# Reordering of the batch-0 start-up: row-bias matmuls, late modulations and v_aug constants across PE and DVE

A Trainium2 kernel in raw Bass, reviewed for correctness before it was run.

## The reference

~~~python
import numpy as np
import jax
import jax.numpy as jnp
def _softmax(x, axis=-1):
    return jax.nn.softmax(x, axis=axis)
def _gelu(x):
    return jax.nn.gelu(x, approximate=True)
def _silu(x):
    return jax.nn.silu(x)
def _sigmoid(x):
    return jax.nn.sigmoid(x)
def _layernorm(x, axis=-1, eps=1e-05):
    m = jnp.mean(x, axis=axis, keepdims=True)
    v = jnp.var(x, axis=axis, keepdims=True)
    return (x - m) / jnp.sqrt(v + eps)
def _scatter_add(tgt, idx, src, axis=0):
    return tgt.at[idx].add(src)
def _segment_sum(src, seg, n):
    return jax.ops.segment_sum(src, seg, n)
kernel_name = 'mk_adaln_d1_jaxref_r4_6a21e9'
def setup_inputs(seed: int=0):
    np.random.seed(seed)
    _w = jnp.asarray
    def _L0_attn_setup():
        import jax, jax.numpy as jnp
        import numpy as np
        H = 16
        D = 256
        def _split_heads(t):
            b, s, _ = t.shape
            return t.reshape(b, s, H, D // H).transpose(0, 2, 1, 3)
        key = jax.random.key(seed)
        ks = jax.random.split(key, 9)
        s = 1.0 / np.sqrt(D).astype(np.float32)
        return {'x': jax.random.normal(ks[0], (2, 512, D), dtype=jnp.float32), 'wq': jax.random.normal(ks[1], (D, D), dtype=jnp.float32) * s, 'bq': jax.random.normal(ks[2], (D,), dtype=jnp.float32) * s, 'wk': jax.random.normal(ks[3], (D, D), dtype=jnp.float32) * s, 'bk': jax.random.normal(ks[4], (D,), dtype=jnp.float32) * s, 'wv': jax.random.normal(ks[5], (D, D), dtype=jnp.float32) * s, 'bv': jax.random.normal(ks[6], (D,), dtype=jnp.float32) * s, 'wo': jax.random.normal(ks[7], (D, D), dtype=jnp.float32) * s, 'bo': jax.random.normal(ks[8], (D,), dtype=jnp.float32) * s}
    _L0_attn_in = _L0_attn_setup()
    def _L0_ffn_setup():
        import jax, jax.numpy as jnp
        import numpy as np
        H_DIM, E_DIM = (256, 128)
        N_SHARED, N_ROUTED, TOP_K = (2, 16, 4)
        B, S = (4, 512)
        key = jax.random.key(seed)
        ks = jax.random.split(key, 6)
        sc = 1.0 / np.sqrt(H_DIM)
        ec = 1.0 / np.sqrt(E_DIM)
        return {'x': jax.random.normal(ks[0], (B, S, H_DIM), dtype=jnp.float32), 'shared_up': jax.random.uniform(ks[1], (N_SHARED, E_DIM, H_DIM), jnp.float32, -sc, sc), 'shared_down': jax.random.uniform(ks[2], (N_SHARED, H_DIM, E_DIM), jnp.float32, -ec, ec), 'routed_up': jax.random.uniform(ks[3], (N_ROUTED, E_DIM, H_DIM), jnp.float32, -sc, sc), 'routed_down': jax.random.uniform(ks[4], (N_ROUTED, H_DIM, E_DIM), jnp.float32, -ec, ec), 'router_w': jax.random.uniform(ks[5], (N_ROUTED, H_DIM), jnp.float32, -sc, sc)}
    _L0_ffn_in = _L0_ffn_setup()
    _L0_c = _w((lambda *s: np.random.randn(*s).astype(np.float32) * 0.05)(8, 256))
    _L0_wmod = _w((lambda *s: np.random.randn(*s).astype(np.float32) * 0.05)(256, 6 * 256) * 256 ** (-0.5))
    _d = {'L0_attn_x': _L0_attn_in['x'], 'L0_attn_wq': _L0_attn_in['wq'], 'L0_attn_bq': _L0_attn_in['bq'], 'L0_attn_wk': _L0_attn_in['wk'], 'L0_attn_bk': _L0_attn_in['bk'], 'L0_attn_wv': _L0_attn_in['wv'], 'L0_attn_bv': _L0_attn_in['bv'], 'L0_attn_wo': _L0_attn_in['wo'], 'L0_attn_bo': _L0_attn_in['bo'], 'L0_ffn_shared_up': _L0_ffn_in['shared_up'], 'L0_ffn_shared_down': _L0_ffn_in['shared_down'], 'L0_ffn_routed_up': _L0_ffn_in['routed_up'], 'L0_ffn_routed_down': _L0_ffn_in['routed_down'], 'L0_ffn_router_w': _L0_ffn_in['router_w'], 'L0_c': _L0_c, 'L0_wmod': _L0_wmod}
    _x0 = _d['L0_attn_x']
    _d['L0_attn_x'] = jax.random.normal(jax.random.fold_in(jax.random.key(seed), 1), (8, 512, 256), dtype=_x0.dtype)
    del _x0
    return _d
def reference(L0_attn_x, L0_attn_wq, L0_attn_bq, L0_attn_wk, L0_attn_bk, L0_attn_wv, L0_attn_bv, L0_attn_wo, L0_attn_bo, L0_ffn_shared_up, L0_ffn_shared_down, L0_ffn_routed_up, L0_ffn_routed_down, L0_ffn_router_w, L0_c, L0_wmod):
    def _L0_attn_ref(x, wq, bq, wk, bk, wv, bv, wo, bo):
        import jax, jax.numpy as jnp
        import numpy as np
        H = 16
        D = 256
        def _split_heads(t):
            b, s, _ = t.shape
            return t.reshape(b, s, H, D // H).transpose(0, 2, 1, 3)
        q = _split_heads(x @ wq + bq)
        k = _split_heads(x @ wk + bk)
        v = _split_heads(x @ wv + bv)
        scale = 1.0 / jnp.sqrt(jnp.asarray(q.shape[-1], q.dtype))
        attn = jnp.einsum('bhqd,bhkd->bhqk', q, k) * scale
        attn = jax.nn.softmax(attn, axis=-1)
        o = jnp.einsum('bhqk,bhkd->bhqd', attn, v)
        b, h, s, d = o.shape
        o = o.transpose(0, 2, 1, 3).reshape(b, s, h * d)
        return o @ wo + bo
    def _L0_ffn_ref(x, shared_up, shared_down, routed_up, routed_down, router_w):
        import jax, jax.numpy as jnp
        import numpy as np
        H_DIM, E_DIM = (256, 128)
        N_SHARED, N_ROUTED, TOP_K = (2, 16, 4)
        B, S = (4, 512)
        b, s, h = x.shape
        xt = x.reshape(-1, h)
        up_s = jnp.einsum('th,seh->tse', xt, shared_up)
        shared = jnp.einsum('tse,she->th', jax.nn.gelu(up_s, approximate=False), shared_down)
        probs = jax.nn.softmax(xt @ router_w.T, axis=-1)
        topk_p, topk_i = jax.lax.top_k(probs, TOP_K)
        gate = jnp.zeros_like(probs).at[jnp.arange(xt.shape[0])[:, None], topk_i].add(topk_p)
        up_r = jnp.einsum('th,reh->tre', xt, routed_up)
        act = jax.nn.gelu(up_r, approximate=False) * gate[:, :, None]
        routed = jnp.einsum('tre,rhe->th', act, routed_down)
        return (shared + routed).reshape(b, s, h)
    x = L0_attn_x
    mod = (_silu(L0_c) @ L0_wmod).reshape(L0_c.shape[0], 6, 1, -1)
    sa, ca, ga, sb, cb, gb = (mod[:, 0], mod[:, 1], mod[:, 2], mod[:, 3], mod[:, 4], mod[:, 5])
    ga = (2 * (ga >= 0) - 1) * jnp.maximum(jnp.abs(ga), 0.25)
    gb = (2 * (gb >= 0) - 1) * jnp.maximum(jnp.abs(gb), 0.25)
    h = _layernorm(x, axis=-1) * (1 + ca) + sa
    x = x + ga * _L0_attn_ref(h, L0_attn_wq, L0_attn_bq, L0_attn_wk, L0_attn_bk, L0_attn_wv, L0_attn_bv, L0_attn_wo, L0_attn_bo)
    h = _layernorm(x, axis=-1) * (1 + cb) + sb
    x = x + gb * _L0_ffn_ref(h, L0_ffn_shared_up, L0_ffn_shared_down, L0_ffn_routed_up, L0_ffn_routed_down, L0_ffn_router_w)
    return x
_drawn_inputs = setup_inputs
def setup_inputs(seed=0):
    import zlib
    import numpy as np
    out = dict(_drawn_inputs(seed))
    spreads = {}
    factors = {'L0_attn_bq': 21.761,
     'L0_attn_bk': 64.0,
     'L0_attn_bv': 3.455,
     'L0_attn_bo': 3.776,
     'L0_ffn_routed_up': 5.216,
     'L0_ffn_routed_down': 4.897,
     'L0_ffn_router_w': 5.544}
    for name, (base, spread) in spreads.items():
        noise = np.random.default_rng([zlib.crc32(name.encode()), seed]).standard_normal(out[name].shape)
        drawn = base * np.exp(spread * noise) if base else spread * noise
        out[name] = jnp.asarray(drawn.astype(out[name].dtype))
    for name, factor in factors.items():
        out[name] = (out[name] * factor).astype(out[name].dtype)
    return out
~~~

## The kernel before

This version failed with a data race:

~~~text
PsumBankConflict: PSUM bank conflict (core 0): PE WRITE(down_bank0) and the earlier DVE READ(down_bank0) both use PSUM bank 6, partitions 0-31, and nothing orders them: the earlier instruction is DVE instruction #25 and engine PE is only synchronized with DVE instructions through #23. Two engines may not access one 2048-byte PSUM bank within the same 32-partition quadrant at the same time, reads included and whether or not their bytes overlap (here partitions 0-127 on DVE and 0-127 on PE): the bank is one single-ported RAM per partition and the hardware does not arbitrate. On trn2 the NEFF runs to completion and NRT reports TRAINIUM_NC_ERROR_TYPE_PSUM_COLLISION (NRT_EXEC_COMPLETED_WITH_ERR, code 1004), a colliding read can return corrupted data and a colliding Activation or DVE write is mostly dropped; measured for every pairing of a PE write, an Activation read or write and a DVE read or write in one block, clean across quadrants and across banks. Order the two with a semaphore wait, or put them on different banks. (neuron-cc's scheduler fences such pairs, in a pass concourse does not run; Tile serializes the accesses to each PSUM bank.)
[cut]
~~~

Parts that the change does not touch are left out, as marked.

~~~python
import concourse.bass as bass
from concourse import mybir
from contextlib import ExitStack
F32 = mybir.dt.float32
F16 = mybir.dt.float16
U32 = mybir.dt.uint32
I32 = mybir.dt.int32
ALU = mybir.AluOpType
ACT = mybir.ActivationFunctionType
AX = mybir.AxisListType
B, S, D = 8, 512, 256
H, DH = 16, 16
E, NSH, NEX = 128, 2, 18
NR, TOPK = NEX - NSH, 4
P = 128
TT = S // P
DC = D // P
G, GH = 4, 4
U = GH * TT
NGELU = 3
VW = DH + 1
NW, WL = 8, 2 * DC * NEX * E // 8
NST = 3
VROW = 2 * -(-(H * VW + P // 4 - VW) // 2)
EPS = 1e-5
SCALE = DH ** -0.5
MINGATE = 0.25
SETS = [0, 5, 10, 14, 18]
SETLEN = 5
NG = B * G
V_KINDS = ("max", "maxT", "oT", "wo", "v", "logit", "gateT")
R_KINDS = ("warm", "first", "exp", "onT", "h1T", "qk", "h2T", "up")
AUG = (16 * 14, 16 * 12)
SKIPPED = {"qk": 2}
F_KINDS = ("first", "onT", "h1T", "qk", "h2T")
NV, NRB = 3, 3
WARM = 2
PER = {"max": 64, "maxT": 4, "exp": 64, "oT": 4, "onT": 2, "wo": 2, "v": 2, "logit": 1, "gateT": 1,
       "h1T": 2, "first": 8, "qk": 4, "h2T": 2, "up": NEX, "pv": 16, "down": NEX * TT}
FIRST, LIGHT = -1, 6
BESIDE = {
# ... lines 42 to 55 left out
MOVED = {("qk", 2, 1): (1, 6), ("qk", 3, 1): (1, 11), ("qk_out", 2, 1): (1, 7), ("qk_out", 3, 1): (1, 12),
         ("qk_in", 2, 1): (1, 14), ("qk_in", 3, 1): (1, 15)}
HEAD = [("x_pre", 0, 1), ("h1T", 0, 0), ("h1T", 1, 0), ("late", 0, 0), ("first", 0, 0), ("first", 1, 0), ("first", 2, 0), ("first", 3, 0)]
EARLY = {("first", 4): 4, ("first", 5): 5, ("first", 6): 8, ("first", 7): 9,
# ... lines 60 to 62 left out
SPLITS = [(0, 3), (0, 7), (0, 11), (2, 11), (3, 9)]
LEAD = {"light": (12, 2, 8), "full": (0, 0, 2)}
EVEN = [1 + 2 * k for k in range(8)]
FULL = {"max": EVEN, "exp": [k + .5 for k in EVEN], "down": [.5 + 3.2 * k for k in range(5)], "up": [16.5 + k for k in range(5)],
        "gated": [17.6, 18.6, 19.6, 20.6, 24.1], "hi": [17.61, 18.61, 19.61, 20.61, 24.11], "turn": [18], "early": [24, 26, 27, 28],
        "pv": [24.5, 25.5, 26.5, 27.5], "ahead": [25.4, 26.4, 27.4, 28.4], "oraw": [28.9]}
LIGHTLY = {**FULL, "max": [1, 3, 5, 7, 9, 11, 13, 15], "turn": [3]}
AFTER = {**FULL, "down": [1 + 4.4 * k for k in range(5)], "up": [3 + 4.4 * k for k in range(5)],
         "gated": [7.4 + 4.4 * k for k in range(5)], "hi": [7.41 + 4.4 * k for k in range(5)]}
TURN_BY_SCALAR = (0, 1)
PLACES = [dict(FULL), dict(FULL), dict(FULL), dict(FULL), LIGHTLY, AFTER]
# ... lines 74 to 86 left out
def slot(g, put):
# ... lines 88 to 118 left out
    if 0 <= g < NG:
        for kc in range(TT):
            put(at["pv"][kc], ("pv", g % G * TT + kc, g // G))
        put(at["oraw"][0], ("oraw", g % G, g // G))
def plan():
# ... lines 124 to 140 left out
PLAN = plan()
# ... lines 142 to 168 left out
RINGS, LAST_LENT, F_RING = rings()
# ... lines 170 to 174 left out
def block_kernel(nc, x, c_t, wmod, wqkvo, bqk_in, bv, bo, w_up, w_down, router, out):
    q_d = nc.dram_tensor("q_parts", (2, DC, P, S), F16, kind="Internal").ap()
    k_d = nc.dram_tensor("k_parts", (2, DC, P, S), F16, kind="Internal").ap()
    gmod_d = nc.dram_tensor("gate_mods", (B, 2 * D), F32, kind="Internal").ap()
    gate_d = nc.dram_tensor("gates_by_expert", (NR, S), F32, kind="Internal").ap()
    ctx = ExitStack()
    with ctx:
        def sb(name, shape, dt=F32):
            return ctx.enter_context(nc.sbuf_tensor(name, shape, dt))
        def sem(name):
            return ctx.enter_context(nc.semaphore(name))
# ... lines 186 to 192 left out
        wd = [sb(f"down_{n}", [P, NEX, D], F16) for n in ("hi", "lo")]
        bqk = sb("bqk", [P, 4])
        bv_all = sb("bv_all", [P, D])
        bo_all = sb("bo_all", [P, D])
# ... lines 197 to 207 left out
        k_aug = [sb(f"k_aug{n}", [P, H // 2, S], F16) for n in range(2)]
        v_aug = [sb(f"v_aug{b}", [P, TT, VROW]) for b in range(2)]
        neg_max = sb("neg_max", [P, TT, P], F16)
        probs = sb("probs", [P, U, S])
# ... lines 212 to 231 left out
        w_st = gates[:, :, :].rearrange("p a n -> p (a n)")[:, 0:NST * WL].rearrange("p (k n) -> p k n", k=NST)
        ident_wide = probs[:, 10, :]
        wide = [gelu[:, 0:2, :].rearrange("p a n -> p (a n)").bitcast(F16).rearrange("p (k n) -> p k n", k=4), act[1][:, 0:4, :]]
        pick = probs[:, 14, 0:12].rearrange("p (k w) -> p k w", w=2)
# ... lines 236 to 241 left out
        VB = [ctx.enter_context(nc.psum_tensor(f"vector_bank{n}", [P, S], F32)) for n in range(NV)]
        RB = [ctx.enter_context(nc.psum_tensor(f"scalar_bank{n}", [P, S], F32)) for n in range(NRB)]
        DB = [ctx.enter_context(nc.psum_tensor(f"down_bank{n}", [P, S], F32)) for n in range(2)]
# ... lines 245 to 258 left out
        s_w4, s_mod_in = [sem("wqk_loaded"), sem("wvo_loaded")], [sem("mod0_loaded"), sem("mod1_loaded")]
        s_small, s_w4hi = sem("biases_loaded"), sem("w4_hi")
        s_w4s, s_silu, s_setup_mm, s_setup_v = sem("w4_split"), sem("silu_steps"), sem("mods_made"), sem("setup_vector")
        s_gm_st = sem("mods_stored")
        s_wst = [sem(f"expert_weights_staged{n}") for n in range(NST)]
        s_whi, s_wlo = sem("expert_weights_hi"), sem("expert_weights_lo")
        s_ct, s_mod0 = sem("c_loaded"), sem("first_mods_made")
        s_xpre, s_xpost = sem("x_pre_loaded"), sem("x_post_loaded")
        s_ga, s_gb = sem("ga_loaded"), sem("gb_loaded")
# ... lines 268 to 279 left out
        s_fin, s_sum, s_out = sem("experts_times_gb"), sem("experts_added"), sem("out_stored")
        s_wide = sem("first_weights_spread")
        s_pick, s_pickT = sem("row_choices"), sem("biases_by_row")
        s_aug0, s_aug1 = sem("first_score_operand_constants"), sem("other_operand_constants")
        block = ctx.enter_context(nc.Block())
        def bank(item):
            return (RB + DB[1:] if item[0] in R_KINDS else VB + DB[:1])[RINGS[item][0]]
        def wait_taken(eng, user):
            if user:
# ... lines 289 to 302 left out
        def _(sp):
# ... lines 304 to 313 left out
            for m in range(2):
                sp.dma_start(w4_st[:, 4 * m:4 * m + 4, :],
                             wqkvo[2 * m:2 * m + 2].rearrange("w (c p) n -> p (w c) n", c=DC)).then_inc(s_w4[m], 16)
            sp.dma_start(bqk[:], bqk_in).then_inc(s_small, 16)
            sp.dma_start(bv_all[:], bv.partition_broadcast(P)).then_inc(s_small, 16)
            sp.dma_start(bo_all[:], bo.partition_broadcast(P)).then_inc(s_small, 16)
            sp.dma_start(wr_st, router.rearrange("(c p) n -> p c n", c=DC)).then_inc(s_small, 16)
            sp.dma_start(wmod_st[:, :, 2 * D:6 * D], mods[:, :, 2 * D:6 * D]).then_inc(s_mod_in[1], 16)
            for n in range(NST):
                stage(n)
            for kind, n, b in PLAN:
# ... lines 325 to 338 left out
                elif kind == "qk_in":
                    m, t = divmod(n, 2)
                    if n == (2 if b == 0 else 0) and b < 2:
                        sp.wait_ge(s_aug0, 2)
                        sp.wait_ge(s_aug1, 2 + 2 * TT)
                    wait(sp, s_qkst[t], 64, b, 32 * m)
                    wait(sp, made["exp"], 64, b - 1, 0)
# ... lines 346 to 351 left out
                elif kind == "no_max":
                    if b < 2:
                        sp.wait_ge(s_aug0, 2)
                        sp.wait_ge(s_aug1, 2 + 2 * TT)
                    wait(sp, made["exp"], 64, b - 1, 0)
                    for odd in range(2):
# ... lines 358 to 392 left out
        def _(pool):
# ... lines 394 to 409 left out
            power(0, mv[0], rstd[0], s_ln1, s_rs1)
            pool.memset(q_aug[1][:].bitcast(U32), 0).then_inc(s_aug1, 1)
            pool.memset(k_aug[1][:].bitcast(U32), 0x3C003C00).then_inc(s_aug1, 1)
            def lo_part(kind, n, b, hi, lo, s_lo):
                wait(pool, taken[kind], PER[kind], b, n + 1 - SKIPPED.get(kind, 0))
                pool.tensor_tensor(lo, f_ring[:, F_RING[kind, n, b][0], :], hi, ALU.subtract).then_inc(s_lo, 1)
            for item in PLAN:
# ... lines 417 to 435 left out
                elif kind == "first":
                    pair, w = divmod(n, 2)
                    wait(pool, taken[kind], PER[kind], b, n + 1)
                    pool.tensor_tensor((q_aug, k_aug)[w][0][:, pair, :], f_ring[:, F_RING[item][0], :], act[0][:, n % SETLEN, :],
                                       ALU.add).then_inc(s_first, 1)
                elif kind == "qk":
# ... lines 442 to 463 left out
        def _(scalar):
            scalar.wait_ge(s_ct, 16)
            scalar.activation(silu_t, ct_st, ACT.Exp, scale=-1.0).then_inc(s_silu, 1)
            for m in range(2):
# ... lines 468 to 470 left out
                if m == 0:
                    for k in range(4):
                        scalar.activation(four_times(wide[0][:, k, :]), first_heads(w4_st[:, k, :]), ACT.Copy).then_inc(s_wide, 1)
            def split_out(item, src, hi, func, **how):
                f = f_ring[:, F_RING[item][0], :]
# ... lines 476 to 478 left out
            for item in PLAN:
# ... lines 480 to 495 left out
                elif kind == "maxT" and by_scalar(item):
                    wait(scalar, made["maxT"], 4, b, n + 1)
                    for j in range(GH):
                        at = 32 + 64 * (j % 2)
                        ins = scalar.activation(q_aug[b % 2][at:at + 1, 2 * n + j // 2, :],
                                                bank(item)[:].bitcast(F16)[32 * j:32 * j + 1, 0:S], ACT.Copy)
                    ins.then_inc(taken["maxT"], 1)
                if kind not in R_KINDS or kind == "warm":
                    continue
                src = bank(item)
                wait(scalar, made[kind], PER[kind], b, n + 1 - SKIPPED.get(kind, 0))
                if kind == "exp":
                    g, kc = n // U, n % U // GH
                    if b == 0 and n == 9:
                        scalar.wait_ge(s_setup_v, 8)
                        scalar.wait_ge(s_gm_st, 16)
                    if n % GH == 0:
                        wait(scalar, made["pv"], G * TT, b, (g - 1) * TT + kc + 1)
                    scalar.activation(probs[:, n % U, :], src[:], ACT.Exp, scale=SCALE).then_inc(taken[kind], 1)
                elif kind == "h1T":
                    if n == 0:
                        if b == 0:
                            scalar.wait_ge(s_mod0, 2)
                        wait(scalar, made["v"], 2, b, 0)
                    split_out(item, src[:], h1[0][:, n, :], ACT.Identity, bias=mods[:, b, n:n + 1], scale=mods[:, b, 2 + n:3 + n])
                elif kind == "first":
                    pair, w = divmod(n, 2)
                    if n == 0:
                        scalar.wait_ge(s_pick, 10)
                    wait(scalar, s_first, 0, 0, n + 1 - SETLEN)
                    scalar.activation(act[0][:, n % SETLEN, :], src[:], ACT.Identity, bias=shift[:, 0, pair, w:w + 1], scale=pick[:, 4, w:w + 1])
                    wait_f(scalar, item)
                    scalar.activation(f_ring[:, F_RING[item][0], :], src[:], ACT.Identity, bias=shift[:, 1, pair, w:w + 1],
                                      scale=pick[:, 5, w:w + 1]).then_inc(taken[kind], 1)
                elif kind == "qk":
                    if b > 0:
                        wait(scalar, s_qkst[n % 2], 64, b, 32 * (n // 2) - 32)
                    split_out(item, src[:], qk[0][:, n % 2, :], ACT.Identity, bias=bqk[:, n % 2 * 2 + n // 2:n % 2 * 2 + n // 2 + 1])
                elif kind == "onT":
                    wait(scalar, made["up"], NEX, b - 1, 0)
# ... lines 536 to 540 left out
                            scalar.wait_ge(s_setup_v, 2)
                        wait(scalar, made["wo"], 2, b, 2)
                    split_out(item, src[:], z[0][:, n, :], ACT.Identity, bias=mods[:, b, 4 + n:5 + n], scale=mods[:, b, 6 + n:7 + n])
                elif kind == "up":
                    wait(scalar, s_elo, NEX, b, n - NGELU + 1)
                    if n < NSH:
                        wait(scalar, made["down"], NEX * TT, b, (n + 1 - SETLEN) * TT)
                        scalar.activation(act[0][:, act_slot(b, n), :], src[:], ACT.Gelu).then_inc(s_ehi, 1)
                    scalar.activation(gelu[:, n % NGELU, :], src[:], ACT.Gelu).then_inc(taken[kind], 1)
        @block.vector
        def _(dve):
            def ln_stats(src, st, m, s_ln, b, ready, per, k):
                wait(dve, ready, per, b, k)
                for t in range(TT):
                    dve.bn_stats(st[:, t, 0:6], src[:, t, :]).then_inc(s_ln, 1)
                for t in range(TT):
                    wait(dve, s_ln, 12, b, t + 1)
                    dve.bn_aggr(m[:, t, :], st[:, t, 0:6]).then_inc(s_ln, 1)
            def ln_rows(dst, src, m, r, s_ln, s_rs, b):
                wait(dve, s_rs, 2, b, 2)
                for t in range(TT):
                    dve.tensor_scalar(dst[:, t, :], src[:, t, :], m[:, t, 0:1], r[:, t:t + 1],
                                      ALU.subtract, ALU.mult).then_inc(s_ln, 1)
            dve.wait_ge(s_const, 6)
            dve.tensor_copy(four_times(ident_wide), ident[:].rearrange("p (h d) -> p h d", d=DH).unsqueeze(2).broadcast_to([P, 8, 4, DH])
                            ).then_inc(s_wide, 1)
            dve.tensor_reduce(pick[:, 0:4, 0], ident[:].rearrange("p (x r d) -> p r x d", x=2, r=4), AX.XY, ALU.add).then_inc(s_pick, 1)
            dve.wait_ge(s_pick, 1)
            row = [pick[:, r:r + 1, 0] for r in range(4)]
            dve.tensor_tensor(pick[:, 4, 0:1], row[0], row[1], ALU.subtract).then_inc(s_pick, 1)
            dve.tensor_tensor(pick[:, 4, 1:2], row[0], row[1], ALU.add).then_inc(s_pick, 1)
            dve.wait_ge(s_pick, 3)
            dve.tensor_tensor(pick[:, 4, 0:1], pick[:, 4, 0:1], row[3], ALU.add).then_inc(s_pick, 1)
            dve.tensor_tensor(pick[:, 4, 1:2], pick[:, 4, 1:2], row[3], ALU.subtract).then_inc(s_pick, 1)
            dve.tensor_copy(pick[:, 5, 0:1], row[1]).then_inc(s_pick, 1)
            dve.tensor_copy(pick[:, 5, 1:2], row[3]).then_inc(s_pick, 1)
            dve.wait_ge(s_pick, 7)
            dve.wait_ge(s_silu, 1)
            dve.tensor_scalar(silu_t, silu_t, 1.0, None, ALU.add).then_inc(s_silu, 1)
            dve.wait_ge(s_silu, 2)
            dve.reciprocal(silu_t, silu_t).then_inc(s_silu, 1)
            dve.wait_ge(s_silu, 3)
            dve.tensor_tensor(silu, silu_t, ct_st, ALU.mult).then_inc(s_silu, 1)
            ln_stats(x_pre, stats, mv[0], s_ln1, 0, s_xpre, 16, 16)
            ln_rows(rows1, x_pre, mv[0], rstd[0], s_ln1, s_rs1, 0)
            made_mods = DB[0][:, 0:8 * B].rearrange("p (k b) -> p b k", k=8)
            dve.wait_ge(s_setup_mm, 1)
            for n, add in ((0, 0.0), (2, 1.0)):
                dve.tensor_scalar(mods[:, :, n:n + 2], made_mods[:, :, n:n + 2], add, None, ALU.add).then_inc(s_mod0, 1)
            for m in range(2):
                lo4, hi4 = (w4[k][:, 2 * m:2 * m + 2].rearrange("p w c n -> p (w c n)") for k in (1, 0))
                dve.wait_ge(s_w4hi, m + 1)
                dve.tensor_tensor(lo4, w4_st[:, 4 * m:4 * m + 4, :].rearrange("p a n -> p (a n)"), hi4,
                                  ALU.subtract).then_inc(s_w4s, 1)
                if m == 0:
                    dve.wait_ge(s_w4s, 1)
                    for k in range(4):
                        dve.tensor_copy(four_times(wide[1][:, k, :]), first_heads(w4[1][:, k // DC, k % DC, :])).then_inc(s_wide, 1)
            for n in range(2):
                for kc in range(TT):
                    dve.memset(v_aug[n][:, kc, :], 1.0).then_inc(s_aug1, 1)
            dve.wait_ge(s_pickT, 1)
            by_row = DB[1][:, 0:8].rearrange("p (k w) -> p k w", w=2)
            for n in range(2):
                dve.tensor_tensor(shift[:, n], by_row, pick[:, 4 + n:5 + n, :].broadcast_to([P, 4, 2]), ALU.mult).then_inc(s_pick, 1)
            dve.wait_ge(s_pick, 9)
            dve.tensor_tensor(shift[:, 1, :, 1:2], shift[:, 1, :, 1:2], row[2].unsqueeze(1).broadcast_to([P, 4, 1]),
                              ALU.add).then_inc(s_pick, 1)
            for item in PLAN:
                kind, n, b = item
                x_post = x_post2[b % 2]
                w_top = lambda k: wait(dve, s_top, 15, b, k)
                if kind == "late":
                    dve.wait_ge(s_setup_mm, 2)
                    for n, add in ((4, 0.0), (6, 1.0)):
                        dve.tensor_scalar(mods[:, :, n:n + 2], made_mods[:, :, n:n + 2], add, None, ALU.add).then_inc(s_setup_v, 1)
                    g = DB[1][0:B, 0:2 * D]
                    dve.wait_ge(s_setup_mm, 3)
                    dve.tensor_scalar(gm[0], g, 0.0, 2.0, ALU.is_ge, ALU.mult).then_inc(s_setup_v, 1)
                    dve.tensor_scalar(gm[1], g, -1.0, MINGATE, ALU.mult, ALU.max).then_inc(s_setup_v, 1)
                    dve.wait_ge(s_setup_v, 4)
                    dve.tensor_tensor(gm[1], gm[1], g, ALU.max).then_inc(s_setup_v, 1)
                    dve.wait_ge(s_setup_v, 5)
                    dve.scalar_tensor_tensor(gm[2], gm[0], -1.0, gm[1], ALU.add, ALU.mult).then_inc(s_setup_v, 1)
                    dve.wait_ge(s_small, 64)
                    dve.tensor_copy(wr[0][:], wr_st).then_inc(s_setup_v, 1)
                    dve.wait_ge(s_setup_v, 7)
                    dve.tensor_tensor(wr[1][:], wr_st, wr[0][:], ALU.subtract).then_inc(s_setup_v, 1)
                elif kind == "stats1" and b > 0:
                    ln_stats(x_pre, stats, mv[0], s_ln1, b, s_xpre, 16, 16)
                elif kind == "rows1" and b > 0:
                    wait(dve, made["h1T"], 2, b, 0)
                    ln_rows(rows1, x_pre, mv[0], rstd[0], s_ln1, s_rs1, b)
                elif kind == "stats2":
                    ln_stats(x_post, logits, mv[1], s_ln2, b, s_x2, 2, 2)
                elif kind == "rows2":
                    ln_rows(rows, x_post, mv[1], rstd[1], s_ln2, s_rs2, b)
                elif kind == "top8":
                    wait(dve, taken["logit"], 1, b, 1)
                    for t in range(TT):
                        dve.max(top8[:, t, :], logits[:, t, :]).then_inc(s_top, 1)
                elif kind == "idx8":
                    w_top(4)
                    for t in range(TT):
                        dve.max_index(idx8[:, t, :], top8[:, t, :], logits[:, t, :]).then_inc(s_top, 1)
                    dve.tensor_tensor(shifted[:], logits[:], top8[:, :, 0:1].broadcast_to([P, TT, NR]),
                                      ALU.subtract).then_inc(s_top, 1)
                elif kind == "hit":
                    w_top(8)
                    dve.tensor_tensor(hit[:], idx8[:, :, 0:TOPK].unsqueeze(3).broadcast_to([P, TT, TOPK, NR]),
                                      expert_no[:].unsqueeze(1).unsqueeze(1).broadcast_to([P, TT, TOPK, NR]),
                                      ALU.is_equal).then_inc(s_top, 1)
                elif kind == "chosen":
                    w_top(10)
                    dve.tensor_reduce(chosen[:], hit[:].rearrange("p t k e -> p t e k"), AX.X, ALU.add).then_inc(s_top, 1)
                elif kind == "esum":
                    wait(dve, s_e16, 1, b, 1)
                    dve.tensor_reduce(esum, e16[:], AX.X, ALU.add).then_inc(s_top, 1)
                elif kind == "einv":
                    w_top(12)
                    dve.reciprocal(esum, esum).then_inc(s_top, 1)
                    w_top(11)
                    dve.tensor_tensor(chosen[:], chosen[:], e16[:], ALU.mult).then_inc(s_top, 1)
                elif kind == "gates":
                    w_top(14)
                    dve.tensor_tensor(chosen[:], chosen[:], esum.unsqueeze(2).broadcast_to([P, TT, NR]),
                                      ALU.mult).then_inc(s_top, 1)
                elif kind == "final":
                    if n == 0:
                        wait(dve, s_gb, 16, b, 16)
                        wait(dve, made["h2T"], 2, min(b + 1, B - 1), 2)
                    wait(dve, made["down"], NEX * TT, b, downs_before_final(n, b))
                    part = rows[:, 2 * n:2 * n + 2, :]
                    dve.tensor_tensor(part, DB[n][:].rearrange("p (t d) -> p t d", t=2),
                                      gb_all[:, 0:1, :].broadcast_to([P, 2, D]), ALU.mult).then_inc(s_fin, 1)
                    if b == B - 1:
                        wait(dve, s_fin, 2, b, n + 1)
                        xs = x_post[:, 2 * n:2 * n + 2, :]
                        dve.tensor_tensor(xs, xs, part, ALU.add).then_inc(s_sum, 1)
                elif kind == "gated" and n >= NSH:
                    g = gelu[:, n % NGELU, :]
                    quarter, rest = divmod(n - NSH, 4)
                    if rest == 0:
# ... lines 684 to 695 left out
                if kind == "max":
                    u = n % U
                    at = 32 * (u // 8 * 2 + u % 2)
                    dve.tensor_reduce(neg_max[:, (u // 2) % TT, at:at + 1],
                                      src[:], AX.X, ALU.max, negate=True).then_inc(done, 1)
                elif kind == "maxT":
                    for j in range(GH):
                        at = 32 + 64 * (j % 2)
                        ins = dve.tensor_copy(q_aug[b % 2][at:at + 1, 2 * n + j // 2, :], src[:].bitcast(F16)[32 * j:32 * j + 1, 0:S])
                    ins.then_inc(done, 1)
                elif kind == "oT":
                    o = src[:].rearrange("p (h w) -> p h w", h=H)
# ... lines 708 to 713 left out
                                      rsum[:, n % 2, :].unsqueeze(2).broadcast_to([P, H, DH]), ALU.mult).then_inc(done, 1)
                elif kind == "wo":
                    if n == 0:
                        wait(dve, s_ga, 16, b, 16)
                    dve.tensor_tensor(rows[:, 2 * n:2 * n + 2, :], src[:].rearrange("p (t d) -> p t d", t=2),
                                      ga_all[:, 0:1, :].broadcast_to([P, 2, D]), ALU.mult).then_inc(done, 1)
                elif kind == "v":
                    if n == 0:
                        dve.wait_ge(s_aug1, 2 + 2 * TT)
                        wait(dve, made["pv"], G * TT, b - 1, 0)
                    by_head = bv_all[:].rearrange("p (h w) -> p h w", h=H)
                    for t in range(2):
                        ins = dve.tensor_tensor(heads_of(v_aug[b % 2][:, 2 * n + t, :]),
                                                src[:, t * D:(t + 1) * D].rearrange("p (h w) -> p h w", h=H),
                                                by_head, ALU.add)
                    ins.then_inc(done, 1)
                elif kind == "logit":
                    dve.tensor_copy(logits[:].rearrange("p t e -> p (t e)"), src[:, 0:TT * NR]).then_inc(done, 1)
                elif kind == "gateT":
                    wait(dve, s_gst, 16, b, 0)
                    dve.tensor_copy(gate_rows[:], src[0:NR, :]).then_inc(done, 1)
        @block.tensor
        def _(pe):
            def split_product(dst, pairs):
                terms = [(a, b) for st, mo in pairs for a, b in ((st[0], mo[0]), (st[0], mo[1]), (st[1], mo[0]))]
                for n, (a, b) in enumerate(terms):
                    ins = pe.matmul(dst, a, b, start=n == 0, stop=n == len(terms) - 1)
                return ins
            def modulations(part):
                pe.wait_ge(s_mod_in[min(part, 1)], 16)
                if part < 2:
                    for k, col in list(enumerate((0, D, 3 * D, 4 * D)))[2 * part:2 * part + 2]:
                        for half in range(2):
                            for c in range(DC):
                                o = DB[0][:, (2 * k + half) * B:(2 * k + half + 1) * B]
                                ins = pe.matmul(o, wmod_st[:, c, col + P * half:col + P * half + P], silu[:, c, :],
                                                start=c == 0, stop=c == DC - 1)
                else:
                    for k, col in enumerate((2 * D, 5 * D)):
                        for c in range(DC):
                            ins = pe.matmul(DB[1][0:B, D * k:D * k + D], silu[:, c, :], wmod_st[:, c, col:col + D],
                                            start=c == 0, stop=c == DC - 1)
                ins.then_inc(s_setup_mm, 1)
            pe.wait_ge(s_silu, 4)
            modulations(0)
            pe.wait_ge(s_const, 7)
            def unit(kind, n):
                u = n % U
                if kind == "exp":
                    return (n // U) * 2 + (u // 2) % 2, 64 * (u % 2), u // 4
                return (n // U) * 2 + u // 8, 64 * (u % 2), (u // 2) % TT
            for item in PLAN:
                kind, n, b = item
                if kind == "warm":
                    wait_bank(pe, item)
                    for k in range(WARM):
                        pe.matmul(bank(item)[:], ident16[:], w4[0][:, 0, :, :].rearrange("p c d -> p (c d)"), start=True, stop=True)
                if kind == "late":
                    modulations(1)
                    modulations(2)
                if kind not in PER:
                    continue
                z, qa, ka = z2[b % 2], q_aug[b % 2], k_aug[b % 2]
                if item in RINGS:
                    wait_bank(pe, item)
                    dst = bank(item)
                sig = made[kind]
                if kind in ("max", "exp"):
                    pair, at, t = unit(kind, n)
                    if kind == "max" and b == 0 and n < 32 and n % 8 == 0:
                        pe.wait_ge(s_first, 2 * (n // 8 + 1))
                    elif kind == "max" and n % 32 == 0:
                        wait(pe, s_aug[n // 32], AUG[n // 32], b + n // 32, 0)
                    if kind == "exp" and n % U == 0:
                        wait(pe, taken["maxT"], 4, b, n // U + 1)
                    st, mo = (qa, ka) if kind == "max" else (ka, qa)
                    pe.matmul(dst[:], st[at:at + 64, pair, t * P:(t + 1) * P], mo[at:at + 64, pair, :],
                              start=True, stop=True).then_inc(sig, 1)
                elif kind == "maxT":
                    wait(pe, taken["max"], PER["max"], b, U * (n + 1))
                    d16 = dst[:].bitcast(F16)
                    for t in range(TT):
                        ins = pe.transpose(d16[:, t * P:(t + 1) * P], neg_max[:, t, :], ident16[:])
                    ins.then_inc(sig, 1)
                elif kind == "pv":
                    g, kc = divmod(n, TT)
                    if n == 0:
                        wait(pe, taken["v"], 2, b, 2)
                    wait(pe, taken["exp"], 64, b, U * g + GH * (kc + 1))
                    for j in range(GH):
                        h = g * GH + j
                        u = kc * GH + j
                        o = bank(("pv", g * TT, b))[32 * j:32 * j + 32, :]
                        ins = pe.matmul(o, v_aug[b % 2][:, kc, h * VW:h * VW + 32], probs[:, u, :], start=kc == 0, stop=kc == TT - 1)
                    ins.then_inc(sig, 1)
                elif kind == "h1T" or kind == "h2T" or kind == "onT":
                    if n == 0:
                        if kind == "h1T":
                            wait(pe, s_ln1, 12, b, 12)
                        elif kind == "h2T":
                            wait(pe, s_ln2, 12, b, 12)
                        else:
                            wait(pe, taken["oT"], 4, b, 4)
                    a = rows1 if kind == "h1T" else rows
                    for t in range(TT):
                        ins = pe.transpose(dst[:, t * P:(t + 1) * P], a[:, t, n * P:(n + 1) * P], ident[:])
                    ins.then_inc(sig, 1)
                elif kind == "oT":
                    if n == 0:
                        wait(pe, taken["pv"], 4, b, 4)
                    for g in range(G):
                        ins = pe.transpose(dst[:, g * P:(g + 1) * P], o_raw[:, g, n * P:(n + 1) * P], ident[:])
                    ins.then_inc(sig, 1)
                elif kind == "first":
                    if n == 0:
                        pe.wait_ge(s_small, 64)
                        for pair in range(4):
                            ins = pe.matmul(DB[1][:, 2 * pair:2 * pair + 2], ident_wide[:, P * pair:P * (pair + 1)], bqk[:, 0:4:2], start=True, stop=True)
                        ins.then_inc(s_pickT, 1)
                        pe.wait_ge(s_wide, 9)
                        pe.wait_ge(s_h1lo, 2)
                    pair, w = divmod(n, 2)
                    split_product(dst[:], [([p[:, DC * w + c, P * pair:P * (pair + 1)] for p in wide], [p[:, c, :] for p in h1])
                                           for c in range(DC)]).then_inc(sig, 1)
                elif kind == "qk":
                    if n == 0:
                        wait(pe, s_h1lo, 2, b, 2)
                    m, w = divmod(n, 2)
                    split_product(dst[:], [([p[:, w, c, m * P:(m + 1) * P] for p in w4],
                                            [p[:, c, :] for p in h1]) for c in range(DC)]).then_inc(sig, 1)
                elif kind == "v" or kind == "wo":
                    a = h1 if kind == "v" else z
                    if n == 0 and kind == "wo":
                        wait(pe, s_onlo, 2, b, 2)
                    if n == 0 and kind == "v" and b == 0:
                        pe.wait_ge(s_w4s, 2)
                    for t in range(2):
                        tok = (2 * n + t) * P
                        ins = split_product(dst[:, t * D:(t + 1) * D],
                                            [([p[:, c, tok:tok + P] for p in a],
                                              [p[:, 2 if kind == "v" else 3, c, :] for p in w4]) for c in range(DC)])
                    ins.then_inc(sig, 1)
                elif kind == "logit":
                    wait(pe, s_h2lo, 2, b, 2)
                    for t in range(TT):
                        ins = split_product(dst[:, t * NR:(t + 1) * NR],
                                            [([p[:, c, t * P:(t + 1) * P] for p in z],
                                              [p[:, c, :] for p in wr]) for c in range(DC)])
                    ins.then_inc(sig, 1)
                elif kind == "gateT":
                    wait(pe, s_top, 15, b, 15)
                    for t in range(TT):
                        ins = pe.transpose(dst[0:NR, t * P:(t + 1) * P], chosen[:, t, :], ident[:])
                    ins.then_inc(sig, 1)
                elif kind == "up":
                    if b == 0 and n == 0:
                        pe.wait_ge(s_wlo, NW)
                    split_product(dst[:], [([p[:, c, n * E:(n + 1) * E] for p in wu],
                                            [p[:, c, :] for p in z]) for c in range(DC)]).then_inc(sig, 1)
                elif kind == "down":
                    c, t = divmod(n, TT)
                    if b == 0 and c == 0 and t % 2 == 0:
                        wait_taken(pe, LAST_LENT[t // 2])
                    if c == 0 and t % 2 == 0:
                        wait(pe, s_fin, 2, b - 1, t // 2 + 1)
                    if t % 2 == 0:
                        wait(pe, s_elo, NEX, b, c + 1)
                    o = DB[t // 2][:, (t % 2) * D:(t % 2 + 1) * D]
                    for k, (a, w) in enumerate(((0, 0), (0, 1), (1, 0))):
                        ins = pe.matmul(o, act[a][:, act_slot(b, c), t * P:(t + 1) * P], wd[w][:, c, :],
                                        start=c == 0 and k == 0 and t % 2 == 0,
                                        stop=c == NEX - 1 and k == 2, skip_group_check=True)
                    ins.then_inc(sig, 1)
def kernel(**inputs):
    import numpy as np
    import concourse.bacc as bacc
    from concourse import mybir as mb
    from concourse.bass_utils import run_bass_kernel_spmd as run
    a = {k[3:]: np.asarray(v) for k, v in inputs.items()}
    laid = {
        "x": a["attn_x"], "c_t": a["c"].T, "wmod": a["wmod"],
        "wqkvo": np.stack([a["attn_wq"], a["attn_wk"], a["attn_wv"], a["attn_wo"]]),
        "bqk": np.stack([a["attn_bq"], a["attn_bk"]]).reshape(4, P).T, "bv": a["attn_bv"], "bo": a["attn_bo"],
        "w_up": np.concatenate([a["ffn_shared_up"], a["ffn_routed_up"]]).reshape(NEX * E, D).T,
        "w_down": np.concatenate([a["ffn_shared_down"], a["ffn_routed_down"]]).transpose(2, 0, 1).reshape(E, NEX * D),
# ... lines 899 to 902 left out
    for name, v in laid.items():
        v = np.ascontiguousarray(v)
        arrays[f"in_{name}"] = v
        args.append(nc.dram_tensor(f"in_{name}", v.shape, mb.dt.from_np(v.dtype), kind="ExternalInput").ap())
    out = nc.dram_tensor("out_0", (B, S, D), mb.dt.float32, kind="ExternalOutput").ap()
# ... lines 908 to 911 left out
~~~

## The change

The `late` step runs right after the first two transposes, so the modulations' use of the two down banks has to be ordered against the Vector engine's start-up reads. The row-bias matmuls move into the `late` step ahead of the modulations. Waits on `s_mod0` and `s_pick` let DVE finish reading each bank before PE rewrites it, and a wait on `s_wide` covers the widened identity. The eight `v_aug` memsets move behind the gate computation, so the Vector engine reaches the bias selection sooner.

~~~diff
--- before.py
+++ after.py
@@ -595,11 +595,8 @@
                 if m == 0:
                     dve.wait_ge(s_w4s, 1)
                     for k in range(4):
                         dve.tensor_copy(four_times(wide[1][:, k, :]), first_heads(w4[1][:, k // DC, k % DC, :])).then_inc(s_wide, 1)
-            for n in range(2):
-                for kc in range(TT):
-                    dve.memset(v_aug[n][:, kc, :], 1.0).then_inc(s_aug1, 1)
             dve.wait_ge(s_pickT, 1)
             by_row = DB[1][:, 0:8].rearrange("p (k w) -> p k w", w=2)
             for n in range(2):
                 dve.tensor_tensor(shift[:, n], by_row, pick[:, 4 + n:5 + n, :].broadcast_to([P, 4, 2]), ALU.mult).then_inc(s_pick, 1)
@@ -621,8 +618,11 @@
                     dve.wait_ge(s_setup_v, 4)
                     dve.tensor_tensor(gm[1], gm[1], g, ALU.max).then_inc(s_setup_v, 1)
                     dve.wait_ge(s_setup_v, 5)
                     dve.scalar_tensor_tensor(gm[2], gm[0], -1.0, gm[1], ALU.add, ALU.mult).then_inc(s_setup_v, 1)
+                    for n in range(2):
+                        for kc in range(TT):
+                            dve.memset(v_aug[n][:, kc, :], 1.0).then_inc(s_aug1, 1)
                     dve.wait_ge(s_small, 64)
                     dve.tensor_copy(wr[0][:], wr_st).then_inc(s_setup_v, 1)
                     dve.wait_ge(s_setup_v, 7)
                     dve.tensor_tensor(wr[1][:], wr_st, wr[0][:], ALU.subtract).then_inc(s_setup_v, 1)
@@ -768,9 +768,16 @@
                     wait_bank(pe, item)
                     for k in range(WARM):
                         pe.matmul(bank(item)[:], ident16[:], w4[0][:, 0, :, :].rearrange("p c d -> p (c d)"), start=True, stop=True)
                 if kind == "late":
+                    pe.wait_ge(s_wide, 5)
+                    pe.wait_ge(s_small, 64)
+                    for pair in range(4):
+                        ins = pe.matmul(DB[1][:, 2 * pair:2 * pair + 2], ident_wide[:, P * pair:P * (pair + 1)], bqk[:, 0:4:2], start=True, stop=True)
+                    ins.then_inc(s_pickT, 1)
+                    pe.wait_ge(s_mod0, 2)
                     modulations(1)
+                    pe.wait_ge(s_pick, 9)
                     modulations(2)
                 if kind not in PER:
                     continue
                 z, qa, ka = z2[b % 2], q_aug[b % 2], k_aug[b % 2]
@@ -825,12 +832,8 @@
                         ins = pe.transpose(dst[:, g * P:(g + 1) * P], o_raw[:, g, n * P:(n + 1) * P], ident[:])
                     ins.then_inc(sig, 1)
                 elif kind == "first":
                     if n == 0:
-                        pe.wait_ge(s_small, 64)
-                        for pair in range(4):
-                            ins = pe.matmul(DB[1][:, 2 * pair:2 * pair + 2], ident_wide[:, P * pair:P * (pair + 1)], bqk[:, 0:4:2], start=True, stop=True)
-                        ins.then_inc(s_pickT, 1)
                         pe.wait_ge(s_wide, 9)
                         pe.wait_ge(s_h1lo, 2)
                     pair, w = divmod(n, 2)
                     split_product(dst[:], [([p[:, DC * w + c, P * pair:P * (pair + 1)] for p in wide], [p[:, c, :] for p in h1])
~~~

## The check

The check is the build for the chip, then a run in the instruction-level simulator with its race detector on. The run must end, and the outputs must be finite and agree with the reference within bounds. The ways it can end:

A. it passes
B. a data race: two accesses to the same memory (SBUF, PSUM or DRAM) that nothing orders, a PSUM bank conflict among them
C. a semaphore race: a wait that different increments can meet, or an increment or clear that is not ordered with a wait and can change what the wait sees
D. deadlock or hang: instructions wait on each other for ever, whether the build finds the cycle, the simulator stops, or the run times out
E. NaN or inf turns up in an output or on the way
F. wrong values: finite, but they differ from the reference by more than the check allows
G. a read of memory that was never written or still holds another tile's data, or an access out of bounds
H. the build refuses the kernel: no space, an operand or instruction that the hardware rules do not allow, or a check of the builder such as low-precision accumulation
I. the chip stops the program with an error

## The review, before the run

**down_bank0.** DVE reads `made_mods` for columns 0:4B in two ops, each with `.then_inc(s_mod0, 1)`. These are DVE #24 and #25, the read named in the report. PE now issues `pe.wait_ge(s_mod0, 2)` before `modulations(1)`. Only DVE increments `s_mod0`, twice in all, so both reads are finished. The later read in DVE's `late` step waits for `s_setup_mm` 2. The reported conflict is closed.

**down_bank1.** PE writes columns 0:8, then `s_pickT`. DVE waits for 1 and reads `by_row` in two multiplies, which take `s_pick` from 7 to 9. The tenth increment does not read PSUM. `pe.wait_ge(s_pick, 9)` therefore orders `modulations(2)` after both reads. Only DVE increments `s_pick`. The old order let the bias matmul overwrite columns 0:8 of the gate modulations before DVE's `late` step read them; the new order removes that too.

**Later lending of both banks.** The first ring users of DB[0] and DB[1] must wait for DVE's `late` reads. That code (`rings`, `wait_bank`) is not shown and is unchanged, so some risk remains.

**Deadlock.** PE's wait for `s_pick` 9 needs `s_pickT` (already issued), `s_w4hi` 2 (Scalar prelude, fed by DMAs), `s_w4s`, and `s_mod0` 2 after `modulations(0)`. None of these needs later PE work. DVE's `late` step waits for `s_setup_mm` 2 and 3, which PE reaches. The `s_small` DMAs are issued in SP's prelude. No cycle found.

**v_aug.** The count is still 2 Pool + 8 DVE = 10 on `s_aug1`. Every visible wait asks for the full `2 + 2 * TT`. The memsets still precede `v` on DVE. Safe.

**probs aliases.** `ident_wide` is row 10 and `pick` is row 14. Scalar waits for `s_pick` 10 at `first` 0, which follows `s_pickT`, so `exp` cannot overwrite the identity before PE has read it. Safe.

**Numerics and shapes.** The matmuls are the same with the same operands. Each bias matmul is a complete start/stop group, and clearing written-bits leaves the data. Safe.

**s_wide: least trust.** Its nine increments come from two engines:
- DVE: 1 for `ident_wide`.
- Scalar: 4 for `wide[0]`, in the `m == 0` branch.
- DVE: 4 for `wide[1]`, after `s_w4hi` 1 and `s_w4s` 1.

The old wait asked for all 9, so only one set of increments could meet it. The new `pe.wait_ge(s_wide, 5)` asks for part.

DVE's last four copies appear to depend only on the first high split, which precedes Scalar's `wide[0]` copies. No visible line orders them against those copies. Value 5 can be 1+4 Scalar, 1+3 Scalar+1 DVE, down to 1+4 DVE. Scalar's four copies and DVE's `lo4` plus copies run at the same time, so the interleaving is real.

By counting, 5 does imply that `ident_wide` is written, because Scalar alone gives only 4. The data is therefore right. It was also already ordered: `h1T` waits for `s_ln1` 12, which DVE reaches after that copy. But which instruction supplies the fifth increment is not determined. A checker that requires a wait to name its increments rejects this. The wait also comes before every new bank access in the `late` step.

Chances: A 25%, B 11%, C 56%, D 3%, E 1%, F 2%, G 1%, H 1%, I 0%.

Forecast: C

## The result

The version failed with a semaphore race.

~~~text
SemaphoreRace: DVE (I-3969) increments semaphore 182:first_weights_spread from 5 to 6 and is not ordered after PE (I-6286)'s wait for it >= 5, which can be met by Activation (I-1384) (incremented it to 2), Activation (I-1385) (incremented it to 3), Activation (I-1386) (incremented it to 4), Activation (I-1387) (incremented it to 5) and also by Activation (I-1384) (incremented it to 2), Activation (I-1385) (incremented it to 3), Activation (I-1386) (incremented it to 4) and this update: on hardware the wait may pass after either.
~~~

## The repair

A later version passed the same check. Against the failing version:

~~~diff
--- before.py
+++ after.py
@@ -272,19 +272,19 @@
         made_lo = {"first": s_first, "onT": s_onlo, "h1T": s_h1lo, "qk": s_qklo, "h2T": s_h2lo}
         s_qkst, s_aug = [sem("q_stored"), sem("k_stored")], [sem("score_operands_loaded"), sem("score_operands_loaded2")]
         s_xg = sem("residual_plus_gated_bias")
         s_on = sem("normalised_steps")
         s_x2 = sem("attention_added")
         s_top, s_e16 = sem("router_steps"), sem("router_exp")
         s_gst, s_gld = sem("gates_stored"), [sem("gates0_loaded"), sem("gates1_loaded")]
         s_ehi, s_gated, s_elo = sem("expert_hi_made"), sem("expert_gated"), sem("expert_lo_made")
         s_fin, s_sum, s_out = sem("experts_times_gb"), sem("experts_added"), sem("out_stored")
-        s_wide = sem("first_weights_spread")
+        s_wide, s_rep = [sem("first_weights_hi"), sem("first_weights_lo")], sem("identity_spread")
         s_pick, s_pickT = sem("row_choices"), sem("biases_by_row")
         s_aug0, s_aug1 = sem("first_score_operand_constants"), sem("other_operand_constants")
         block = ctx.enter_context(nc.Block())
         def bank(item):
             return (RB + DB[1:] if item[0] in R_KINDS else VB + DB[:1])[RINGS[item][0]]
         def wait_taken(eng, user):
             if user:
                 kind, n, b = user
                 if kind == "setup":
@@ -464,19 +464,19 @@
         def _(scalar):
             scalar.wait_ge(s_ct, 16)
             scalar.activation(silu_t, ct_st, ACT.Exp, scale=-1.0).then_inc(s_silu, 1)
             for m in range(2):
                 scalar.wait_ge(s_w4[m], 16)
                 scalar.activation(w4[0][:, 2 * m:2 * m + 2].rearrange("p w c n -> p (w c n)"),
                                   w4_st[:, 4 * m:4 * m + 4, :].rearrange("p a n -> p (a n)"), ACT.Copy).then_inc(s_w4hi, 1)
                 if m == 0:
                     for k in range(4):
-                        scalar.activation(four_times(wide[0][:, k, :]), first_heads(w4_st[:, k, :]), ACT.Copy).then_inc(s_wide, 1)
+                        scalar.activation(four_times(wide[0][:, k, :]), first_heads(w4_st[:, k, :]), ACT.Copy).then_inc(s_wide[0], 1)
             def split_out(item, src, hi, func, **how):
                 f = f_ring[:, F_RING[item][0], :]
                 scalar.activation(hi, src, func, **how)
                 wait_f(scalar, item)
                 scalar.activation(f, src, func, **how).then_inc(taken[item[0]], 1)
             for item in PLAN:
                 kind, n, b = item
                 z = z2[b % 2]
                 if kind == "e16":
@@ -557,19 +557,19 @@
                     wait(dve, s_ln, 12, b, t + 1)
                     dve.bn_aggr(m[:, t, :], st[:, t, 0:6]).then_inc(s_ln, 1)
             def ln_rows(dst, src, m, r, s_ln, s_rs, b):
                 wait(dve, s_rs, 2, b, 2)
                 for t in range(TT):
                     dve.tensor_scalar(dst[:, t, :], src[:, t, :], m[:, t, 0:1], r[:, t:t + 1],
                                       ALU.subtract, ALU.mult).then_inc(s_ln, 1)
             dve.wait_ge(s_const, 6)
             dve.tensor_copy(four_times(ident_wide), ident[:].rearrange("p (h d) -> p h d", d=DH).unsqueeze(2).broadcast_to([P, 8, 4, DH])
-                            ).then_inc(s_wide, 1)
+                            ).then_inc(s_rep, 1)
             dve.tensor_reduce(pick[:, 0:4, 0], ident[:].rearrange("p (x r d) -> p r x d", x=2, r=4), AX.XY, ALU.add).then_inc(s_pick, 1)
             dve.wait_ge(s_pick, 1)
             row = [pick[:, r:r + 1, 0] for r in range(4)]
             dve.tensor_tensor(pick[:, 4, 0:1], row[0], row[1], ALU.subtract).then_inc(s_pick, 1)
             dve.tensor_tensor(pick[:, 4, 1:2], row[0], row[1], ALU.add).then_inc(s_pick, 1)
             dve.wait_ge(s_pick, 3)
             dve.tensor_tensor(pick[:, 4, 0:1], pick[:, 4, 0:1], row[3], ALU.add).then_inc(s_pick, 1)
             dve.tensor_tensor(pick[:, 4, 1:2], pick[:, 4, 1:2], row[3], ALU.subtract).then_inc(s_pick, 1)
             dve.tensor_copy(pick[:, 5, 0:1], row[1]).then_inc(s_pick, 1)
@@ -589,19 +589,19 @@
                 dve.tensor_scalar(mods[:, :, n:n + 2], made_mods[:, :, n:n + 2], add, None, ALU.add).then_inc(s_mod0, 1)
             for m in range(2):
                 lo4, hi4 = (w4[k][:, 2 * m:2 * m + 2].rearrange("p w c n -> p (w c n)") for k in (1, 0))
                 dve.wait_ge(s_w4hi, m + 1)
                 dve.tensor_tensor(lo4, w4_st[:, 4 * m:4 * m + 4, :].rearrange("p a n -> p (a n)"), hi4,
                                   ALU.subtract).then_inc(s_w4s, 1)
                 if m == 0:
                     dve.wait_ge(s_w4s, 1)
                     for k in range(4):
-                        dve.tensor_copy(four_times(wide[1][:, k, :]), first_heads(w4[1][:, k // DC, k % DC, :])).then_inc(s_wide, 1)
+                        dve.tensor_copy(four_times(wide[1][:, k, :]), first_heads(w4[1][:, k // DC, k % DC, :])).then_inc(s_wide[1], 1)
             dve.wait_ge(s_pickT, 1)
             by_row = DB[1][:, 0:8].rearrange("p (k w) -> p k w", w=2)
             for n in range(2):
                 dve.tensor_tensor(shift[:, n], by_row, pick[:, 4 + n:5 + n, :].broadcast_to([P, 4, 2]), ALU.mult).then_inc(s_pick, 1)
             dve.wait_ge(s_pick, 9)
             dve.tensor_tensor(shift[:, 1, :, 1:2], shift[:, 1, :, 1:2], row[2].unsqueeze(1).broadcast_to([P, 4, 1]),
                               ALU.add).then_inc(s_pick, 1)
             for item in PLAN:
                 kind, n, b = item
@@ -763,19 +763,19 @@
                     return (n // U) * 2 + (u // 2) % 2, 64 * (u % 2), u // 4
                 return (n // U) * 2 + u // 8, 64 * (u % 2), (u // 2) % TT
             for item in PLAN:
                 kind, n, b = item
                 if kind == "warm":
                     wait_bank(pe, item)
                     for k in range(WARM):
                         pe.matmul(bank(item)[:], ident16[:], w4[0][:, 0, :, :].rearrange("p c d -> p (c d)"), start=True, stop=True)
                 if kind == "late":
-                    pe.wait_ge(s_wide, 5)
+                    pe.wait_ge(s_rep, 1)
                     pe.wait_ge(s_small, 64)
                     for pair in range(4):
                         ins = pe.matmul(DB[1][:, 2 * pair:2 * pair + 2], ident_wide[:, P * pair:P * (pair + 1)], bqk[:, 0:4:2], start=True, stop=True)
                     ins.then_inc(s_pickT, 1)
                     pe.wait_ge(s_mod0, 2)
                     modulations(1)
                     pe.wait_ge(s_pick, 9)
                     modulations(2)
                 if kind not in PER:
@@ -827,19 +827,20 @@
                     ins.then_inc(sig, 1)
                 elif kind == "oT":
                     if n == 0:
                         wait(pe, taken["pv"], 4, b, 4)
                     for g in range(G):
                         ins = pe.transpose(dst[:, g * P:(g + 1) * P], o_raw[:, g, n * P:(n + 1) * P], ident[:])
                     ins.then_inc(sig, 1)
                 elif kind == "first":
                     if n == 0:
-                        pe.wait_ge(s_wide, 9)
+                        pe.wait_ge(s_wide[0], 4)
+                        pe.wait_ge(s_wide[1], 4)
                         pe.wait_ge(s_h1lo, 2)
                     pair, w = divmod(n, 2)
                     split_product(dst[:], [([p[:, DC * w + c, P * pair:P * (pair + 1)] for p in wide], [p[:, c, :] for p in h1])
                                            for c in range(DC)]).then_inc(sig, 1)
                 elif kind == "qk":
                     if n == 0:
                         wait(pe, s_h1lo, 2, b, 2)
                     m, w = divmod(n, 2)
                     split_product(dst[:], [([p[:, w, c, m * P:(m + 1) * P] for p in w4],
~~~

## Why

The fault is the partial wait `pe.wait_ge(s_wide, 5)` in PE's `late` step, on a semaphore that two engines raise without a fixed order. `s_wide` receives nine increments:

- DVE gives one, on the copy into `ident_wide`, near the start of its program.
- Scalar gives four, on the copies into `wide[0]`, after its first `s_w4hi` increment.
- DVE gives four more, on the copies into `wide[1]`, after `dve.wait_ge(s_w4hi, m + 1)` and `dve.wait_ge(s_w4s, 1)`.

Scalar raises `s_w4hi` with the instruction ahead of its four `wide[0]` copies. DVE's `lo4` subtraction waits for that increment and for none of those four copies, and DVE's own `wide[1]` copies follow it. Scalar's four copies and DVE's last four can therefore run at the same time.

In the simulated run the `ident_wide` copy took the value to 1. The four Scalar instructions took it to 2, 3, 4 and 5, as the message lists. DVE I-3969, which moves it from 5 to 6, is then DVE's second increment, the `k = 0` copy into `wide[1]`.

Nothing places that copy after PE's wait. DVE's next dependence on PE, `dve.wait_ge(s_pickT, 1)`, stands after all four copies. So 1 + 4 Scalar meets the wait, and so does 1 + 3 Scalar + this copy. The message lists these two sets, leaving out the first increment, which both share. The previous wait for 9 asked for every increment, so only one set could meet it.

The wait's purpose was still met. Scalar alone supplies at most 4, and DVE's first increment is the `ident_wide` copy. Any 5 therefore includes that copy.

The copy was also ordered already. The earlier PSUM message says PE was "only synchronized with DVE instructions through #23". Counting DVE instructions without the waits, the `ident_wide` copy is #1 and the last `ln_rows` instruction is #23. That matches `h1T`'s wait for `s_ln1` 12.

In the repair, two lines remove the reported race: `.then_inc(s_rep, 1)` on the `ident_wide` copy and `pe.wait_ge(s_rep, 1)` in `late`. `s_rep` has one producer and one increment, so the wait can be met in one way only. It also stops holding PE back for the weight copies, which the bias matmuls do not read. The ambiguity is cured, but no wrong data was cured, because none could follow from it.

Splitting `s_wide` into `s_wide[0]` and `s_wide[1]`, each waited to 4, goes further than the message requires. Once `ident_wide` has its own semaphore, one `s_wide` with a wait for all 8 should also have a single satisfying set; that form was not run. The passing version supports this. As far as the shown lines go, `s_aug1` still takes two increments from Pool and eight from DVE, and its waits ask for all ten.

The `s_mod0` and `s_pick` waits and the move of the `v_aug` memsets have nothing to do with this message, and the move of the bias matmuls bears on it as the reason for the new `s_wide` wait. They stand unchanged in the version that passed. The evidence does not settle whether the failing version had a further fault behind this one, except that the passing version differs from it only in these semaphores.

## On a chip

By the code, this instance would not read wrong data on a chip: every way to reach 5 includes the `ident_wide` copy, and that copy is also covered by the `s_ln1` wait. This rests on the increment counts and on the Trainium skill's PSUM page, which says that VectorE's queue is strict FIFO and that an engine instruction's semaphore update fires on its completion. No chip run is shown; here the checker objects to the ambiguity itself.

## The review in hindsight

The review was right. The deciding step was to list the producers of `s_wide` per engine and compare the new threshold with the total: "The old wait asked for all 9, so only one set of increments could meet it. The new `pe.wait_ge(s_wide, 5)` asks for part." It then looked for a line ordering DVE's `wide[1]` copies against Scalar's `wide[0]` copies and found none: DVE's copies appeared to depend on the first high split, not on Scalar's copies. Its "1+3 Scalar+1 DVE" is the second set in the tool's message.

It also kept two questions apart. It showed that 5 implies a finished `ident_wide`, so the data is right, and still did not take that as proof that the check passes. Its remark that `h1T`'s wait on `s_ln1` already covered the copy agrees with the "through #23" of the earlier message. The other suspicions it closed, on both down banks, the `v_aug` count and the `probs` aliases, concern lines that the passing version keeps as they were.

## What to carry to other kernels

When a change adds a wait for less than the full count of a semaphore, list every increment by engine and ask which sets can reach that value. If two engines can supply the last increment and nothing orders them, the check can refuse the wait, as it did here, even when every set happens to include the instruction that matters. Give the event its own semaphore, as the repair does with `s_rep`. Look first whether an earlier wait already orders the data.
